# Attention block: first-chunk feature transposes rescheduled and the Vector engine's normalisation steps reordered

A Trainium2 kernel in raw Bass, reviewed for correctness before it was run.

## The reference

~~~python
import numpy as np
import jax
import jax.numpy as jnp
def _softmax(x, axis=-1):
    return jax.nn.softmax(x, axis=axis)
def _gelu(x):
    return jax.nn.gelu(x, approximate=True)
def _silu(x):
    return jax.nn.silu(x)
def _sigmoid(x):
    return jax.nn.sigmoid(x)
def _layernorm(x, axis=-1, eps=1e-05):
    m = jnp.mean(x, axis=axis, keepdims=True)
    v = jnp.var(x, axis=axis, keepdims=True)
    return (x - m) / jnp.sqrt(v + eps)
def _scatter_add(tgt, idx, src, axis=0):
    return tgt.at[idx].add(src)
def _segment_sum(src, seg, n):
    return jax.ops.segment_sum(src, seg, n)
kernel_name = 'mk_macaron_d1_jaxref_r4_05bff1'
def setup_inputs(seed: int=0):
    np.random.seed(seed)
    _w = jnp.asarray
    def _L0_attn_setup():
        import jax, jax.numpy as jnp
        import numpy as np
        B, T, D_MODEL = (2, 256, 256)
        H, DEPTH = (8, 5)
        DH = D_MODEL // H
        key = jax.random.key(seed)
        k_x, k_wp, k_bp, k_wv, k_wo = jax.random.split(key, 5)
        x = jax.random.normal(k_x, (B, T, D_MODEL), dtype=jnp.float32)
        Wp = jax.random.normal(k_wp, (D_MODEL, H * DEPTH), dtype=jnp.float32) * 0.02
        bp = jnp.zeros((H * DEPTH,), dtype=jnp.float32)
        Wv = jax.random.normal(k_wv, (D_MODEL, D_MODEL), dtype=jnp.float32) * 0.02
        Wo = jax.random.normal(k_wo, (D_MODEL, D_MODEL), dtype=jnp.float32) * 0.02
        return {'x': x, 'Wp': Wp, 'bp': bp, 'Wv': Wv, 'Wo': Wo}
    _L0_attn_in = _L0_attn_setup()
    def _L0_ffn_setup():
        import math
        import jax, jax.numpy as jnp
        import numpy as np
        HIDDEN = 256
        INTER = 1024
        EXPERTS = 8
        B, T = (4, 512)
        EPS = 1e-12
        CAP_FACTOR = 1.0
        MIN_CAP = 4
        def layer_norm(x, g, b, eps=EPS):
            m = jnp.mean(x, axis=-1, keepdims=True)
            v = jnp.var(x, axis=-1, keepdims=True)
            return (x - m) * jax.lax.rsqrt(v + eps) * g + b
        def top1_gate(x, wg, capacity):
            logits = x @ wg
            gates = jax.nn.softmax(logits, axis=-1)
            E = wg.shape[-1]
            idx = jnp.argmax(gates, axis=-1)
            mask1 = jax.nn.one_hot(idx, E, dtype=gates.dtype)
            locations = jnp.cumsum(mask1, axis=0) - mask1
            mask1 = mask1 * (locations < capacity).astype(gates.dtype)
            gates1_s = jnp.sum(gates * mask1, axis=-1)
            loc_s = jnp.sum(locations * mask1, axis=-1).astype(jnp.int32)
            loc_oh = jax.nn.one_hot(loc_s, capacity, dtype=gates.dtype)
            combine = gates1_s[:, None, None] * mask1[:, :, None] * loc_oh[:, None, :]
            dispatch = jax.lax.stop_gradient((combine > 0).astype(x.dtype))
            return (combine, dispatch)
        key = jax.random.key(seed)
        ks = jax.random.split(key, 8)
        s = 0.02
        return {'x': jax.random.normal(ks[0], (B, T, HIDDEN), jnp.float32), 'attn_nw': jnp.ones((HIDDEN,), jnp.float32), 'attn_nb': jnp.zeros((HIDDEN,), jnp.float32), 'wg': jax.random.normal(ks[1], (HIDDEN, EXPERTS), jnp.float32) * s, 'inter_w': jax.random.normal(ks[2], (EXPERTS, HIDDEN, INTER), jnp.float32) * s, 'inter_b': jnp.zeros((EXPERTS, INTER), jnp.float32), 'output_w': jax.random.normal(ks[3], (EXPERTS, INTER, HIDDEN), jnp.float32) * s, 'output_b': jnp.zeros((EXPERTS, HIDDEN), jnp.float32), 'res_inter_w': jax.random.normal(ks[4], (HIDDEN, INTER), jnp.float32) * s, 'res_inter_b': jnp.zeros((INTER,), jnp.float32), 'res_output_w': jax.random.normal(ks[5], (INTER, HIDDEN), jnp.float32) * s, 'res_output_b': jnp.zeros((HIDDEN,), jnp.float32), 'res_coef': jax.random.normal(ks[6], (HIDDEN, 2), jnp.float32) * s}
    _L0_ffn_in = _L0_ffn_setup()
    _d = {'L0_attn_x': _L0_attn_in['x'], 'L0_attn_Wp': _L0_attn_in['Wp'], 'L0_attn_bp': _L0_attn_in['bp'], 'L0_attn_Wv': _L0_attn_in['Wv'], 'L0_attn_Wo': _L0_attn_in['Wo'], 'L0_ffn_attn_nw': _L0_ffn_in['attn_nw'], 'L0_ffn_attn_nb': _L0_ffn_in['attn_nb'], 'L0_ffn_wg': _L0_ffn_in['wg'], 'L0_ffn_inter_w': _L0_ffn_in['inter_w'], 'L0_ffn_inter_b': _L0_ffn_in['inter_b'], 'L0_ffn_output_w': _L0_ffn_in['output_w'], 'L0_ffn_output_b': _L0_ffn_in['output_b'], 'L0_ffn_res_inter_w': _L0_ffn_in['res_inter_w'], 'L0_ffn_res_inter_b': _L0_ffn_in['res_inter_b'], 'L0_ffn_res_output_w': _L0_ffn_in['res_output_w'], 'L0_ffn_res_output_b': _L0_ffn_in['res_output_b'], 'L0_ffn_res_coef': _L0_ffn_in['res_coef']}
    _x0 = _d['L0_attn_x']
    _d['L0_attn_x'] = jax.random.normal(jax.random.fold_in(jax.random.key(seed), 1), (2, 2048, 256), dtype=_x0.dtype)
    del _x0
    return _d
def reference(L0_attn_x, L0_attn_Wp, L0_attn_bp, L0_attn_Wv, L0_attn_Wo, L0_ffn_attn_nw, L0_ffn_attn_nb, L0_ffn_wg, L0_ffn_inter_w, L0_ffn_inter_b, L0_ffn_output_w, L0_ffn_output_b, L0_ffn_res_inter_w, L0_ffn_res_inter_b, L0_ffn_res_output_w, L0_ffn_res_output_b, L0_ffn_res_coef):
    def _L0_attn_ref(x, Wp, bp, Wv, Wo):
        import jax, jax.numpy as jnp
        import numpy as np
        B, T, D_MODEL = (2, 256, 256)
        H, DEPTH = (8, 5)
        DH = D_MODEL // H
        Bx, Tx, d = x.shape
        paths = jax.nn.sigmoid(x @ Wp + bp)
        paths = paths.reshape(Bx, Tx, H, DEPTH).transpose(0, 2, 1, 3)
        pq = paths[:, :, :, None, :]
        pk = paths[:, :, None, :, :]
        agree = pq * pk + (1.0 - pq) * (1.0 - pk)
        sim = jnp.cumprod(agree, axis=-1).sum(axis=-1) / DEPTH
        mask = jnp.triu(jnp.ones((Tx, Tx), dtype=bool), k=1)
        sim = jnp.where(mask[None, None], -jnp.inf, sim)
        attn = jax.nn.softmax(sim, axis=-1)
        V = (x @ Wv).reshape(Bx, Tx, H, DH).transpose(0, 2, 1, 3)
        ctx = jnp.einsum('bhqk,bhkd->bhqd', attn, V)
        ctx = ctx.transpose(0, 2, 1, 3).reshape(Bx, Tx, d)
        return ctx @ Wo
    def _L0_ffn_ref(x, attn_nw, attn_nb, wg, inter_w, inter_b, output_w, output_b, res_inter_w, res_inter_b, res_output_w, res_output_b, res_coef):
        import math
        import jax, jax.numpy as jnp
        import numpy as np
        HIDDEN = 256
        INTER = 1024
        EXPERTS = 8
        B, T = (4, 512)
        EPS = 1e-12
        CAP_FACTOR = 1.0
        MIN_CAP = 4
        def layer_norm(x, g, b, eps=EPS):
            m = jnp.mean(x, axis=-1, keepdims=True)
            v = jnp.var(x, axis=-1, keepdims=True)
            return (x - m) * jax.lax.rsqrt(v + eps) * g + b
        def top1_gate(x, wg, capacity):
            logits = x @ wg
            gates = jax.nn.softmax(logits, axis=-1)
            E = wg.shape[-1]
            idx = jnp.argmax(gates, axis=-1)
            mask1 = jax.nn.one_hot(idx, E, dtype=gates.dtype)
            locations = jnp.cumsum(mask1, axis=0) - mask1
            mask1 = mask1 * (locations < capacity).astype(gates.dtype)
            gates1_s = jnp.sum(gates * mask1, axis=-1)
            loc_s = jnp.sum(locations * mask1, axis=-1).astype(jnp.int32)
            loc_oh = jax.nn.one_hot(loc_s, capacity, dtype=gates.dtype)
            combine = gates1_s[:, None, None] * mask1[:, :, None] * loc_oh[:, None, :]
            dispatch = jax.lax.stop_gradient((combine > 0).astype(x.dtype))
            return (combine, dispatch)
        Bx, Tx, M = x.shape
        S = Bx * Tx
        E = wg.shape[-1]
        capacity = max(MIN_CAP, math.ceil(S / E * CAP_FACTOR))
        residual = x.reshape(S, M)
        attn_out = layer_norm(residual, attn_nw, attn_nb)
        combine, dispatch = top1_gate(attn_out, wg, capacity)
        dispatched = jnp.einsum('sec,sm->ecm', dispatch, attn_out)
        h = jax.nn.gelu(jnp.einsum('ecm,emi->eci', dispatched, inter_w) + inter_b[:, None, :], approximate=True)
        expert_out = jnp.einsum('eci,eim->ecm', h, output_w) + output_b[:, None, :]
        moe_out = jnp.einsum('sec,ecm->sm', combine, expert_out)
        rh = jax.nn.gelu(attn_out @ res_inter_w + res_inter_b, approximate=True)
        res_mlp_out = rh @ res_output_w + res_output_b
        coef = jax.nn.softmax(attn_out @ res_coef, axis=-1)
        out = res_mlp_out * coef[:, :1] + moe_out * coef[:, 1:]
        out = out + residual
        return out.reshape(Bx, Tx, M)
    x = L0_attn_x
    x = x + 0.5 * _L0_ffn_ref(_layernorm(x, axis=-1), L0_ffn_attn_nw, L0_ffn_attn_nb, L0_ffn_wg, L0_ffn_inter_w, L0_ffn_inter_b, L0_ffn_output_w, L0_ffn_output_b, L0_ffn_res_inter_w, L0_ffn_res_inter_b, L0_ffn_res_output_w, L0_ffn_res_output_b, L0_ffn_res_coef)
    x = x + _L0_attn_ref(_layernorm(x, axis=-1), L0_attn_Wp, L0_attn_bp, L0_attn_Wv, L0_attn_Wo)
    x = x + 0.5 * _L0_ffn_ref(_layernorm(x, axis=-1), L0_ffn_attn_nw, L0_ffn_attn_nb, L0_ffn_wg, L0_ffn_inter_w, L0_ffn_inter_b, L0_ffn_output_w, L0_ffn_output_b, L0_ffn_res_inter_w, L0_ffn_res_inter_b, L0_ffn_res_output_w, L0_ffn_res_output_b, L0_ffn_res_coef)
    return x
_drawn_inputs = setup_inputs
def setup_inputs(seed=0):
    import zlib
    import numpy as np
    out = dict(_drawn_inputs(seed))
    spreads = {'L0_attn_bp': (0.0, 0.8),
     'L0_ffn_attn_nw': (1.0, 0.6),
     'L0_ffn_attn_nb': (0.0, 0.8),
     'L0_ffn_inter_b': (0.0, 0.8),
     'L0_ffn_output_b': (0.0, 0.8),
     'L0_ffn_res_inter_b': (0.0, 0.769),
     'L0_ffn_res_output_b': (0.0, 0.283)}
    factors = {'L0_attn_Wp': 8.0,
     'L0_attn_Wv': 8.0,
     'L0_attn_Wo': 8.0,
     'L0_ffn_wg': 6.76,
     'L0_ffn_inter_w': 8.0,
     'L0_ffn_output_w': 8.0,
     'L0_ffn_res_coef': 5.495}
    for name, (base, spread) in spreads.items():
        noise = np.random.default_rng([zlib.crc32(name.encode()), seed]).standard_normal(out[name].shape)
        drawn = base * np.exp(spread * noise) if base else spread * noise
        out[name] = jnp.asarray(drawn.astype(out[name].dtype))
    for name, factor in factors.items():
        out[name] = (out[name] * factor).astype(out[name].dtype)
    return out
~~~

## The kernel before

This version passed the check below.

Parts that the change does not touch are left out, as marked.

~~~python
from contextlib import ExitStack
from math import sqrt
import concourse.bass as bass
from concourse import mybir
F32, F32R, F16, I32, U32 = (mybir.dt.float32, mybir.dt.float32r, mybir.dt.float16, mybir.dt.int32,
                            mybir.dt.uint32)
ALU = mybir.AluOpType
ACT = mybir.ActivationFunctionType
AX = mybir.AxisListType.X
P = 128
D = 256
KD = D // P
BATCH, SEQ = 2, 2048
TOKENS = BATCH * SEQ
NT = TOKENS // P
TT = 4
CH = TT * P
NC = TOKENS // CH
INTER = 1024
NK = INTER // P
NE = 8
CAP = TOKENS // NE
assert CAP == CH
NG = NE + 2
LN_EPS, FFN_EPS = 1e-5, 1e-12
H, DEPTH, DH = 8, 5, 32
NF = 2 ** DEPTH
ROW = D + 1
HG = 4
QC = SEQ // CH
MASKED = -30000.0
UP_BANKS, H_RING, HS_RING = 2, 2, 4
AHEAD = 2
# ... lines 34 to 37 left out
def macaron(nc, x, Wp, bp, Wv, Wo, nw, nb, wg, inter_w, inter_b, output_w, output_b,
# ... lines 39 to 41 left out
    slots_in = nc.dram_tensor("slots_in", [2 * TOKENS, ROW], F32).ap()
    moe_rows = nc.dram_tensor("moe_rows", [2 * TOKENS, D], F32).ap()
    with ExitStack() as top:
        def sb(name, shape, dt=F32):
            return top.enter_context(nc.sbuf_tensor(name, shape, dt))
# ... lines 47 to 60 left out
        x_in = [top.enter_context(nc.semaphore(f"x_in{i}")) for i in range(3)]
        constants(nc, mem, wg, res_coef, nw, nb, inter_b, res_inter_b, x_tiles, x_in)
        for layer in range(2):
            with ExitStack() as ffn:
                aT_all = ffn.enter_context(nc.sbuf_tensor(f"aT_all{layer}", [P, KD, TOKENS], F32))
                w_in = [ffn.enter_context(nc.semaphore(f"e{layer}_w_in{i}")) for i in range(2)]
                rows_in = ffn.enter_context(nc.semaphore(f"e{layer}_rows_in"))
                feed = ExpertFeed(nc, aT_all, w_in, rows_in, inter_w, output_w, slots_in)
                dense_block(nc, mem, layer, aT_all, feed, x_tiles if layer == 0 else None, x_in, res_inter_w,
                            res_output_w, res_output_b, slots_in, moe_rows)
                expert_block(nc, mem, layer, feed, output_b, moe_rows)
            if layer == 0:
                attention_block(nc, mem, Wp, bp, Wv, Wo, moe_rows)
            else:
                last_block(nc, mem, moe_rows, out_tiles)
def load_x(nc, mem, sp, x_tiles, x_in, c):
    rows = slice(c * TT, (c + 1) * TT)
    sp.dma_start(mem["x_all"][:, rows, :], x_tiles[:, rows, :]).then_inc(x_in[min(c, 2)], 16)
def constants(nc, mem, wg, res_coef, nw, nb, inter_b, res_inter_b, x_tiles, x_in):
    id32, id16, mask16, before16 = mem["id32"], mem["id16"], mem["mask16"], mem["before16"]
    NV = NE * NK + NK + 2 * KD
    with ExitStack() as ctx:
        rows = ctx.enter_context(nc.sbuf_tensor("vec_rows", [NV, P], F32))
        ids = ctx.enter_context(nc.sbuf_tensor("token_ids", [P, NT], I32))
        ranks = ctx.enter_context(nc.sbuf_tensor("rank_ids", [P, NE], I32))
        vec_ps = ctx.enter_context(nc.psum_tensor("vec_ps", [P, NV], F32))
        loaded = ctx.enter_context(nc.semaphore("c_loaded"))
        filled = ctx.enter_context(nc.semaphore("c_filled"))
        made = ctx.enter_context(nc.semaphore("c_made"))
        turned = ctx.enter_context(nc.semaphore("c_turned"))
# ... lines 91 to 137 left out
class Mlp:
    def __init__(self, nc, ctx, tag):
        def sb(name, shape, dt=F32):
            return ctx.enter_context(nc.sbuf_tensor(f"{tag}_{name}", shape, dt))
        def sem(name):
            return ctx.enter_context(nc.semaphore(f"{tag}_{name}"))
# ... lines 144 to 147 left out
        self.up_ps = [ctx.enter_context(nc.psum_tensor(f"{tag}_up{i}", [P, CH], F32)) for i in range(UP_BANKS)]
        self.down_ps = [ctx.enter_context(nc.psum_tensor(f"{tag}_down{i}", [P, CH], F32)) for i in range(TT)]
        self.side = [ctx.enter_context(nc.psum_tensor(f"{tag}_side{i}", [P, CH], F32)) for i in range(2)]
# ... lines 151 to 157 left out
    def split_x_hi(self, dve, c, source):
        if not (isinstance(c, int) and c == 0):
            dve.wait_ge(self.up_done, c * NK)
        self.nc.vector.tensor_copy(self.x_hi[:], source).then_inc(self.x_hid, 1)
# ... lines 162 to 164 left out
    def up(self, pe, c, k, w1_hi, w1_lo, first):
        nc = self.nc
        if not (first and k < UP_BANKS):
            pe.wait_ge(self.gelu_done, c * NK + (k - UP_BANKS + 1))
        bank = self.up_ps[k % UP_BANKS]
        n = 0
        for w, xs in ((w1_hi, self.x_hi), (w1_lo, self.x_hi), (w1_hi, self.x_lo)):
            if k == 0:
                pe.wait_ge(self.x_hid if xs is self.x_hi else self.x_split, c + 1)
            for kd in range(KD):
                last = nc.tensor.matmul(bank[:], w(kd), xs[:, kd, :], start=(n == 0), stop=(n == 3 * KD - 1))
                n += 1
        last.then_inc(self.up_done, 1)
    def gelu(self, act, c, k, bias, first):
        act.wait_ge(self.up_done, c * NK + (k + 1))
        if not (first and k < H_RING):
            act.wait_ge(self.h_split, c * NK + (k - H_RING + 1))
        if not (first and k < HS_RING):
            act.wait_ge(self.down_done, c * NK + (k - HS_RING + 1))
        for to in (self.h[:, k % H_RING, :], self.h_hi[:, k % HS_RING, :]):
            i = self.nc.scalar.activation(to, self.up_ps[k % UP_BANKS][:], ACT.Gelu_apprx_tanh, bias=bias)
        i.then_inc(self.gelu_done, 1)
    def split_h(self, dve, c, k, first):
        nc = self.nc
        dve.wait_ge(self.gelu_done, c * NK + (k + 1))
        if not (first and k < HS_RING):
            dve.wait_ge(self.down_done, c * NK + (k - HS_RING + 1))
        h, hi, lo = self.h[:, k % H_RING, :], self.h_hi[:, k % HS_RING, :], self.h_lo[:, k % HS_RING, :]
        nc.vector.tensor_tensor(lo, h, hi, ALU.subtract).then_inc(self.h_split, 1)
    def down(self, pe, c, k, w2_hi, w2_lo, first):
        nc = self.nc
        pe.wait_ge(self.h_split, c * NK + (k + 1))
        if k == 0 and not first:
            pe.wait_ge(self.evacuated, c)
        for t in range(TT):
# ... lines 200 to 205 left out
        last.then_inc(self.down_done, 1)
    def tensor_chunk(self, pe, c, weights, first=False, beside=None):
        for s in range(NK + AHEAD):
            if s < NK:
                w1_hi, w1_lo, _, _ = weights(pe, s, True)
                self.up(pe, c, s, w1_hi, w1_lo, first)
            if s >= AHEAD:
                k = s - AHEAD
                _, _, w2_hi, w2_lo = weights(pe, k, False)
                self.down(pe, c, k, w2_hi, w2_lo, first)
                if beside and k in beside:
                    beside[k]()
def split_sems(ctx, nc, tag, names):
    return {n: ctx.enter_context(nc.semaphore(f"{tag}_{n}")) for n in names.split()}
# ... lines 220 to 222 left out
def dense_block(nc, mem, layer, aT_all, feed, x_tiles, x_in, res_w1, res_w2, res_b2, slots_in,
# ... lines 224 to 226 left out
    with ExitStack() as ctx:
        def sb(name, shape, dt=F32):
            return ctx.enter_context(nc.sbuf_tensor(f"{tag}_{name}", shape, dt))
# ... lines 230 to 257 left out
        w_in = [ctx.enter_context(nc.semaphore(f"{tag}_w_in{i}")) for i in range(2)]
        w_hid = [ctx.enter_context(nc.semaphore(f"{tag}_w_hid{i}")) for i in range(2)]
        w_split = [ctx.enter_context(nc.semaphore(f"{tag}_w_split{i}")) for i in range(2)]
        NB = NE * NK + NK
# ... lines 262 to 266 left out
        def _(sp):
            sp.dma_start(raw1, res_w1.rearrange("(k p) n -> p k n", p=P)).then_inc(w_in[0], 16)
            sp.dma_start(raw2, res_w2.rearrange("(k p) n -> p k n", p=P)).then_inc(w_in[1], 16)
            sp.dma_start(b2[:], whole(res_b2, P)).then_inc(s["b2_in"], 16)
            if x_tiles is not None:
                for c in range(2, NC):
                    load_x(nc, mem, sp, x_tiles, x_in, c)
            sp.wait_ge(s["zeros_ready"], 1)
            for rows, width in ((slots_in, ROW),) + (((moe_rows, D),) if x_tiles is not None else ()):
                for i in range(TOKENS // CH):
                    sp.dma_start(rows[i * CH:(i + 1) * CH, :].rearrange("(p a) d -> p a d", a=TT),
# ... lines 278 to 281 left out
        def _(pool):
            nc.gpsimd.memset(zeros[:], 0.0).then_inc(s["zeros_ready"], 1)
            nc.gpsimd.tensor_scalar(y_all[:, :, D], mem["spare"][:], 1.0 - TOKENS, None, ALU.add)
            def norm(a):
                pool.wait_ge(s["var_ready"], a + 1)
# ... lines 287 to 293 left out
            pool.wait_ge(s["scatter_ready"], 1)
            pool.wait_ge(s["zeroed"], 16 * (TOKENS // CH) * (2 if x_tiles is not None else 1))
            for t in range(NT):
                nc.gpsimd.indirect_dma_start(
                    out=slots_in, out_offset=bass.IndirectOffsetOnAxis(ap=scatter_at[:, t:t + 1], axis=0),
                    in_=y_all[:, t, :], in_offset=None).then_inc(s["scattered"], 16)
            pool.wait_ge(s["scattered"], 16 * NT)
        @block.vector
        def _(dve):
            v = nc.vector
            def stats_of(a):
# ... lines 305 to 311 left out
                dve.wait_ge(s["stat_chain"], a * 2 + 2)
                v.tensor_scalar(var[:, 0, :], mv[:, :, 1], LN_EPS, None, ALU.add)
                v.tensor_scalar(var[:, 1, :], mv[:, :, 1], 1.0 + FFN_EPS, FFN_EPS * LN_EPS, ALU.mult,
                                ALU.add).then_inc(s["var_ready"], 1)
            def y_of(a):
                dve.wait_ge(s["rstd_ready"], a + 1)
                if not (isinstance(a, int) and a == 0):
                    dve.wait_ge(s["turned"], a)
                    dve.wait_ge(s["y_kept"], a)
# ... lines 321 to 353 left out
            def rows_T(c):
                return aT_all[:, :, bass.ds(c * CH, CH)]
            def mlp(c, first=False, beside=None, last=False):
                for k in range(NK):
                    if k == NK - 1 and not last:
                        dve.wait_ge(s["aT_ready"], c + 2)
                        m.split_x_hi(dve, c + 1, rows_T(c + 1))
                    m.split_h(dve, c, k, first)
                    if k == NK - 1 and not last:
                        m.split_x_lo(dve, c + 1, rows_T(c + 1))
                    for f in (beside or {}).get(k, ()):
                        f()
                empty(c)
            def norms(c):
# ... lines 368 to 370 left out
                at[0] = [lambda: stats_of(a)]
                if not (isinstance(c, int) and c == 0):
                    at[0].insert(0, lambda: mix_of(p - 1))
                if not (isinstance(c, int) and b == NC):
                    at[4].append(lambda: stats_of(b))
                    at[5] = [lambda: y_of(b)]
# ... lines 377 to 425 left out
            def address():
                link(v.tensor_scalar(keep[:], loc[:], float(CAP), None, ALU.is_lt))
                link(v.tensor_tensor(t1[:], loc[:], base[:], ALU.add))
                link(v.tensor_tensor(t1[:], t1[:], mem["spare"][:], ALU.subtract))
# ... lines 430 to 443 left out
        def _(act):
            def aT_of(a):
                act.wait_ge(s["turned"], a + 1)
                if not (isinstance(a, int) and a == 0):
                    act.wait_ge(s["logits_done"], a)
                for kd in range(KD):
# ... lines 450 to 453 left out
            def th_of(a):
                act.wait_ge(s["dif_ready"], a + 1)
                nc.scalar.activation(th[:], dif[:], ACT.Tanh, scale=0.5).then_inc(s["th_ready"], 1)
            def mlp(c, first=False, beside=None):
                for k in range(NK):
                    m.gelu(act, c, k, b1[k], first)
                    for f in (beside or {}).get(k, ()):
                        f()
            def norms(c):
                p, a, b = c * 2, c * 2 + 1, c * 2 + 2
                at = {3: [lambda: th_of(p)], 4: [lambda: aT_of(a)], 7: [lambda: th_of(a)]}
                if not (isinstance(c, int) and b == NC):
                    at[7].insert(0, lambda: aT_of(b))
                return at
# ... lines 468 to 483 left out
        def _(pe):
            def turn(a):
                pe.wait_ge(s["y_ready"], a + 1)
                if not (isinstance(a, int) and a == 0):
                    pe.wait_ge(s["aT_ready"], a)
                    pe.wait_ge(s["dif_ready"], a)
# ... lines 490 to 508 left out
            def weights(pe, k, is_up, first=False):
                if first and k == 0:
                    pe.wait_ge(w_split[0 if is_up else 1], 1)
                n = slice(k * P, (k + 1) * P)
                return (lambda kd: w1[0][:, kd, n]), (lambda kd: w1[1][:, kd, n]), w2[0][:, k, :], w2[1][:, k, :]
            def norms(c):
                p, a, b = c * 2, c * 2 + 1, c * 2 + 2
                at = {0: lambda: route(p), 2: lambda: turn(a), 4: lambda: route(a)}
                if not (isinstance(c, int) and b == NC):
                    at[6] = lambda: turn(b)
                return at
            turn(0)
            m.tensor_chunk(pe, 0, lambda pe, k, is_up: weights(pe, k, is_up, True), True, norms(0))
            with pe.Fori(1, 3) as c:
# ... lines 523 to 527 left out
W_RING, W_AHEAD = 8, 4
class ExpertFeed:
    WEIGHT_CHUNKS = NC // 2
    ROW_CHUNKS = NC // 2 + -(-TT * ROW // CH)
# ... lines 532 to 541 left out
    def load_weights(self, sp, e, waits):
        HALF = NK // 2
        for half, (sem, value) in enumerate(waits):
            sp.wait_ge(sem, value)
            sp.dma_start(self.raw1[:, half], self.w1_rows[e, :, :, half * HALF * P:(half + 1) * HALF * P]).then_inc(self.w_in[half], 16)
# ... lines 547 to 551 left out
def expert_block(nc, mem, layer, feed, output_b, moe_rows):
    tag = f"e{layer}"
    vecT = mem["vecT"]
    HALF = NK // 2
    with ExitStack() as ctx:
        def sb(name, shape, dt=F32):
            return ctx.enter_context(nc.sbuf_tensor(f"{tag}_{name}", shape, dt))
# ... lines 559 to 569 left out
        NB = NE * NK + NK
# ... lines 571 to 580 left out
        def _(pool):
            def give_back(e, first=False):
# ... lines 583 to 588 left out
                for t in range(TT):
                    nc.gpsimd.indirect_dma_start(
                        out=moe_rows, out_offset=bass.IndirectOffsetOnAxis(ap=to[:, t:t + 1], axis=0),
                        in_=done[:, t, :], in_offset=None).then_inc(s["stored"], 16)
            give_back(0, first=True)
            with pool.Fori(1, NE) as e:
# ... lines 595 to 597 left out
        def _(dve):
# ... lines 599 to 611 left out
            def tokens_of(e):
                dve.wait_ge(feed.rows_in, (e + 1) * 16)
                marks = rows[:, :, D]
                v.tensor_scalar(empty[:], marks, 0.0, None, ALU.is_equal).then_inc(s["token_chain"], 1)
                dve.wait_ge(s["token_chain"], e * 2 + 1)
                v.scalar_tensor_tensor(empty[:], mem["spare"][:, bass.ds(e * TT, TT)], 1.0, empty[:], ALU.add,
# ... lines 618 to 620 left out
            def expert(e, first=False, last=False):
                for k in range(NK):
                    if k == 4:
# ... lines 624 to 627 left out
                        if not last:
                            dve.wait_ge(s["to_ready"], e + 1)
                            tokens_of(e + 1)
                    if k == NK - 1 and not last:
                        dve.wait_ge(s["aT_ready"], e + 2)
                        m.split_x_hi(dve, e + 1, aT[:])
                    m.split_h(dve, e, k, first)
                    if k == NK - 1 and not last:
                        m.split_x_lo(dve, e + 1, aT[:])
                    if not (last and k + W_AHEAD >= NK):
                        if not (first and k + W_AHEAD < W_RING):
                            dve.wait_ge(m.down_done, e * NK + (k + W_AHEAD - W_RING + 1))
                        split_w(e, k + W_AHEAD)
# ... lines 641 to 659 left out
        def _(act):
            def aT_of(e, first=False):
                act.wait_ge(s["turned"], e + 1)
                if not first:
                    act.wait_ge(m.x_split, e)
                for kd in range(KD):
                    i = nc.scalar.activation(aT[:, kd, :], m.side[kd][:], ACT.Identity, bias=shift[kd], scale=gain[kd])
                i.then_inc(s["aT_ready"], 1)
            def expert(e, first=False, last=False):
                for k in range(NK):
                    m.gelu(act, e, k, vecT[:, bass.ds(e * NK + k, 1)], first)
                    if k == 4 and not last:
                        aT_of(e + 1)
            aT_of(0, True)
            expert(0, first=True)
            with act.Fori(1, NE - 1) as e:
                expert(e)
            expert(NE - 1, last=True)
        @block.tensor
        def _(pe):
            def turn(e, first=False):
                pe.wait_ge(feed.rows_in, (e + 1) * 16)
                if not first:
                    pe.wait_ge(s["aT_ready"], e)
                for kd in range(KD):
                    for t in range(TT):
                        i = nc.tensor.transpose(m.side[kd][:, t * P:(t + 1) * P], rows[:, t, kd * P:(kd + 1) * P],
                                                mem["id32"][:])
                i.then_inc(s["turned"], 1)
            def expert(e, first=False, last=False):
                def weights(pe, k, is_up):
                    r = k % W_RING
                    if is_up:
                        pe.wait_ge(s["w_split"], e * NK + (k + 1))
                    return (lambda kd: w1[0][:, r, kd, :]), (lambda kd: w1[1][:, r, kd, :]), w2[0][:, r, :], w2[1][:, r, :]
                m.tensor_chunk(pe, e, weights, first, None if last else {2: lambda: turn(e + 1)})
            turn(0, True)
            expert(0, first=True)
            with pe.Fori(1, NE - 1) as e:
                expert(e)
            expert(NE - 1, last=True)
NP2 = HG // 2
PAIRS = [(c, g, j, hp) for c in range(QC) for g in range(H // HG) for j in range(TT * (c + 1)) for hp in range(NP2)]
P_RING = 4
NPROJ = D + H * DEPTH
V_RING = SEQ // P + 2 * TT
TH_BEHIND = 3
def first_pair(c):
    return next(i for i, q in enumerate(PAIRS) if q[0] == c)
def features_at(k, ahead):
    return {k + h: [("features", ahead, h)] for h in range(H)}
SIDE = [
    {5: [("output", -1, None)], **features_at(8, 1)},
    {5: [("output", -1, None)], 9: [("turn", 1, None)], 11: [("project", 1, None)], **features_at(23, 1)},
    {5: [("output", -1, None)], 9: [("turn", 1, None)], 11: [("project", 1, None)], **features_at(24, 1),
     38: [("turn", 2, None)], 40: [("project", 2, None)]},
    {5: [("output", -1, None)], 22: [("turn", 2, None)], 24: [("project", 2, None)], **features_at(42, 1)},
]
SIDE_FIRST = {0: [("turn", 1, None)], 2: [("project", 1, None)], **features_at(8, 1)}
def combine_rows(nc, mem, dve, moe, came, value, combined, n):
    dve.wait_ge(came, value)
    for t in range(TT):
        i = nc.vector.scalar_tensor_tensor(mem["x_all"][:, n * TT + t, :], moe[:, t, :],
                                           mem["moe_w"][:, bass.ds(n * TT + t, 1)], mem["x_all"][:, n * TT + t, :],
                                           ALU.mult, ALU.add)
    i.then_inc(combined, 1)
def chunk_rows(moe_rows, n, chunks=1):
    return moe_rows[n * chunks * CH:(n + 1) * chunks * CH, :].rearrange("(t p) d -> p t d", p=P)
def attention_block(nc, mem, Wp, bp, Wv, Wo, moe_rows):
    x_all = mem["x_all"]
    with ExitStack() as ctx:
        def sb(name, shape, dt=F32):
            return ctx.enter_context(nc.sbuf_tensor(f"a_{name}", shape, dt))
        def ps(name, shape):
            return ctx.enter_context(nc.psum_tensor(f"a_{name}", shape, F32))
        KT = sb("KT", [P, H, SEQ], F16)
        QT = sb("QT", [P, 2, H, CH], F16)
        V = sb("V", [P, V_RING, D])
        probs = sb("probs", [P, P_RING, 2, CH])
        wvp, wo = sb("wvp", [P, KD, NPROJ]), sb("wo", [P, KD, D])
        bpb = sb("bpb", [P, H * DEPTH])
        moe = sb("moe", [P, 2, TT, D])
        stats, mv = sb("stats", [P, TT, 6]), sb("mv", [P, TT, 2])
        var, rstd = sb("var", [P, TT]), sb("rstd", [P, TT])
        y, yT = sb("y", [P, TT, D]), sb("yT", [P, KD, CH])
        z, th = sb("z", [P, TT, H * DEPTH]), sb("th", [P, TT, H * DEPTH])
        mono, coef = sb("mono", [P, TT * H, NF]), sb("coef", [P, NF])
        feat, hl = sb("feat", [P, TT * H, NF]), sb("hl", [P, TT * H, 2, NF], F16)
        Kf, Qf = sb("Kf", [P, TT * H, 4 * NF], F16), sb("Qf", [P, TT * H, 4 * NF], F16)
        cc, dd = sb("cc", [P, H // HG, CH]), sb("dd", [P, H // HG, CH])
        rr = sb("rr", [P, CH])
        ctxn = sb("ctxn", [P, H // HG, CH])
        S = [ps(f"S{i}", [P, 2, CH]) for i in range(2)]
        cx = [ps(f"cx{i}", [P, CH]) for i in range(2)]
        misc = [ps(f"misc{i}", [P, CH]) for i in range(2)]
        s = split_sems(ctx, nc, "a", "w_in chain combined var_ready rstd_ready y_ready turned yT_ready proj_done "
                       "proj_read th_ready f_ready fT_done feat_read s_done exp_done pv_done "
                       "norm_chain ctx_ready wo_done added coef_ready f_ready_chain")
        moe_in = [ctx.enter_context(nc.semaphore(f"a_moe_in{i}")) for i in range(2)]
        cx_free = [ctx.enter_context(nc.semaphore(f"a_cx_free{i}")) for i in range(NP2)]
        block = ctx.enter_context(nc.Block())
        NPAIR = len(PAIRS)
        def v_tile(n, t):
            return (n * TT + t) % V_RING
        def side(n):
            return {k: [w for w in what if 0 <= n + w[1] < NC] for k, what in
                    (SIDE_FIRST if n == 0 else SIDE[n % QC]).items()}
        @block.sync
        def _(sp):
            def load_moe(n):
                sp.dma_start(moe[:, n % 2, :, :], chunk_rows(moe_rows, n)).then_inc(moe_in[n % 2], 16)
            load_moe(0)
            sp.dma_start(wvp[:, :, 0:D], Wv.rearrange("(k p) n -> p k n", p=P)).then_inc(s["w_in"], 16)
            sp.dma_start(wvp[:, :, D:NPROJ], Wp.rearrange("(k p) n -> p k n", p=P)).then_inc(s["w_in"], 16)
# ... lines 774 to 789 left out
        def _(pe):
            def turn(n, _):
                pe.wait_ge(s["y_ready"], n + 1)
                if n % QC >= 2:
                    pe.wait_ge(s["added"], n - 1)
                elif n % QC == 1 and n > 1:
                    pe.wait_ge(s["added"], n - 2)
                elif n:
# ... lines 798 to 802 left out
                i.then_inc(s["turned"], 1)
            def project(n, _):
                pe.wait_ge(s["yT_ready"], n + 1)
                if n == 0:
# ... lines 807 to 814 left out
            def turn_features(n, h):
                if h == 0:
                    pe.wait_ge(s["f_ready"], n + 1)
                if h >= 2:
                    pe.wait_ge(s["feat_read"], n * H + (h - 1))
                elif n % QC == 1 and n > 1:
                    pe.wait_ge(s["added"], n - 1)
                else:
                    later = 1 if n and n % QC == 0 else 0
                    pe.wait_ge(s["proj_read"], (n + later) * TT + (3 + h))
                bank = misc[h % 2][:].bitcast(F16)
                for of, f in enumerate((Kf, Qf)):
                    for t in range(TT):
                        at = of * CH + t * P
                        i = nc.tensor.transpose(bank[:, at:at + P], f[:, t * H + h, :], mem["id16"][:])
                i.then_inc(s["fT_done"], 1)
            def output(n, _):
                pe.wait_ge(s["ctx_ready"], (n + 1) * 2)
                c, more = n % QC, n + 2 < NC
                if n == NC - 1:
                    pe.wait_ge(s["added"], n)
                elif c == QC - 2 and more:
                    pe.wait_ge(s["proj_read"], (n + 3) * TT)
                else:
                    pe.wait_ge(s["feat_read"], (n + 2) * H)
                for t in range(TT):
# ... lines 841 to 844 left out
            def scores(b, p):
                c, g, j, hp = PAIRS[p]
                lo = max(j - TT * c, 0) * P
                if p == first_pair(c):
                    pe.wait_ge(s["feat_read"], (b * QC + c + 1) * H)
                if b * NPAIR + p >= 2:
                    pe.wait_ge(s["exp_done"], b * NPAIR + (p - 1))
# ... lines 852 to 860 left out
            def contexts(b, p):
                c, g, j, hp = PAIRS[p]
                n = b * QC + c
                lo = max(j - TT * c, 0) * P
                pe.wait_ge(s["exp_done"], b * NPAIR + (p + 1))
                if j == 0 and (n, g) != (0, 0):
                    pe.wait_ge(cx_free[hp], n * 2 + g)
                flags = dict(start=(j == 0), stop=(j == TT * (c + 1) - 1))
                for what in range(2):
                    for i in range(2):
                        h = g * HG + hp * 2 + i
                        q = 32 * (i + 2 * (what ^ hp))
                        w = mem["ones32"][:] if what else V[:, v_tile(b * QC, j), h * DH:(h + 1) * DH]
                        last = nc.tensor.matmul(cx[hp][q:q + DH, lo:CH], w, probs[:, p % P_RING, i, lo:CH], **flags)
                last.then_inc(s["pv_done"], 1)
            do = dict(turn=turn, project=project, features=turn_features, output=output)
            turn(0, None)
            project(0, None)
            for h in range(H):
                turn_features(0, h)
            scores(0, 0)
            for n in range(NC):
                b, c = n // QC, n % QC
                at, p0, steps = side(n), first_pair(c), 4 * TT * (c + 1)
                for k in range(steps):
# ... lines 886 to 891 left out
                if n + 1 < NC:
                    scores((n + 1) // QC, first_pair((n + 1) % QC))
            output(NC - 1, None)
        @block.scalar
        def _(act):
# ... lines 897 to 913 left out
            for n in range(NC):
                at = side(n)
                for k in range(4 * TT * (n % QC + 1)):
                    exps(n // QC, first_pair(n % QC) + k)
                    for what, ahead, _ in at.get(k - 1, ()):
                        if what == "turn":
                            yT_of(n + ahead)
                    for what, ahead, _ in at.get(k - TH_BEHIND, ()):
                        if what == "project":
                            th_of(n + ahead)
        @block.vector
        def _(dve):
            v = nc.vector
            CHAIN, FCHAIN = 2, DEPTH + 3
            def rows_of(n):
# ... lines 929 to 937 left out
                dve.wait_ge(s["chain"], n * CHAIN + 2)
                v.tensor_scalar(var[:], mv[:, :, 1], LN_EPS, None, ALU.add).then_inc(s["var_ready"], 1)
                dve.wait_ge(s["rstd_ready"], n + 1)
                if n:
# ... lines 942 to 946 left out
            def read_projection(n):
                if n == 0:
                    dve.wait_ge(s["w_in"], 64)
                for t in range(TT):
                    dve.wait_ge(s["proj_done"], n * TT + (t + 1))
                    v.tensor_copy(V[:, v_tile(n, t), :], misc[t % 2][:, 0:D])
                    v.tensor_tensor(z[:, t, :], misc[t % 2][:, D:NPROJ], bpb[:], ALU.add).then_inc(s["proj_read"], 1)
            def features(n):
                dve.wait_ge(s["th_ready"], n + 1)
                if n == 0:
                    dve.wait_ge(s["coef_ready"], 1)
                else:
                    dve.wait_ge(s["fT_done"], n * H)
                k = [0]
                def link(i):
                    k[0] += 1
                    i.then_inc(s["f_ready_chain"], 1)
                    dve.wait_ge(s["f_ready_chain"], n * FCHAIN + k[0])
                thv = th[:].rearrange("p t (h d) -> p (t h) d", d=DEPTH)
                for d in range(DEPTH):
                    w = 2 ** d
                    link(v.tensor_tensor(mono[:, :, w:2 * w], mono[:, :, 0:w],
                                         thv[:, :, d:d + 1].to_broadcast([P, TT * H, w]), ALU.mult))
                link(v.tensor_tensor(feat[:], mono[:], coef[:].unsqueeze(1).to_broadcast([P, TT * H, NF]), ALU.mult))
                link(v.tensor_copy(hl[:, :, 0, :], feat[:]))
                link(v.tensor_tensor(hl[:, :, 1, :], feat[:], hl[:, :, 0, :], ALU.subtract))
                assert k[0] == FCHAIN
                both = hl[:].rearrange("p n a f -> p n (a f)").unsqueeze(2).to_broadcast([P, TT * H, 2, 2 * NF])
                v.tensor_copy(Kf[:].rearrange("p n (r f) -> p n r f", r=2), both)
                for a in range(2):
                    i = v.tensor_copy(Qf[:].rearrange("p n (a r f) -> p n a r f", a=2, r=2)[:, :, a],
                                      hl[:, :, a, :].unsqueeze(2).to_broadcast([P, TT * H, 2, NF]))
                i.then_inc(s["f_ready"], 1)
            def read_features(n):
                c = n % QC
                for h in range(H):
                    dve.wait_ge(s["fT_done"], n * H + (h + 1))
                    bank = misc[h % 2][:].bitcast(F16)
                    v.tensor_copy(KT[:, h, c * CH:(c + 1) * CH], bank[:, 0:CH])
                    v.tensor_copy(QT[:, c % 2, h, :], bank[:, CH:2 * CH]).then_inc(s["feat_read"], 1)
            def read_contexts(n, g):
                b, c = n // QC, n % QC
                last = max(i for i, q in enumerate(PAIRS) if q[:2] == (c, g))
                h = P // 2
                for hp in range(NP2):
                    dve.wait_ge(s["pv_done"], b * NPAIR + (last - NP2 + 1 + hp + 1))
                    own, other = slice(hp * h, hp * h + h), slice(h - hp * h, P - hp * h)
                    v.tensor_copy(dd[own, g, :], cx[hp][other, :])
                    v.tensor_copy(cc[own, g, :], cx[hp][own, :]).then_inc(cx_free[hp], 1)
            def divide(n, g):
                k = n * 2 + g
                for hp in range(NP2):
                    dve.wait_ge(cx_free[hp], k + 1)
                v.reciprocal(rr[:], dd[:, g, :]).then_inc(s["norm_chain"], 1)
                dve.wait_ge(s["norm_chain"], k + 1)
                v.tensor_tensor(ctxn[:, g, :], cc[:, g, :], rr[:], ALU.mult).then_inc(s["ctx_ready"], 1)
            def add_output(n):
                dve.wait_ge(s["wo_done"], n + 1)
                for i in range(2):
                    rows = x_all[:, n * TT + 2 * i:n * TT + 2 * i + 2, :]
                    last = v.tensor_tensor(rows, rows, misc[i][:].rearrange("p (t d) -> p t d", d=D), ALU.add)
                last.then_inc(s["added"], 1)
            rows_of(0)
            rows_of(1)
            read_projection(0)
            features(0)
            read_features(0)
            for n in range(NC):
                c, next_batch = n % QC, n + 2 < NC
                if n == 0:
                    read_projection(1)
                    features(1)
                elif c == 0:
                    add_output(n - 1)
                elif c < QC - 1:
                    rows_of(n + 1)
                    add_output(n - 1)
                    read_projection(n + 1)
                    if c > 1:
                        features(n + 1)
                else:
                    add_output(n - 1)
                    if next_batch:
                        features(n + 1)
                        rows_of(n + 2)
                        read_projection(n + 2)
                read_contexts(n, 0)
                if c == 1:
                    features(n + 1)
                if c < QC - 1:
                    read_features(n + 1)
                    divide(n, 0)
                else:
                    divide(n, 0)
                    if next_batch:
                        read_features(n + 1)
                        features(n + 2)
                if c == QC - 2 and next_batch:
                    rows_of(n + 2)
                    read_projection(n + 2)
                read_contexts(n, 1)
                divide(n, 1)
            add_output(NC - 1)
def last_block(nc, mem, moe_rows, out_tiles):
    with ExitStack() as ctx:
        moe = ctx.enter_context(nc.sbuf_tensor("l_moe", [P, NT, D], F32))
        moe_in = [ctx.enter_context(nc.semaphore(f"l_moe_in{n}")) for n in range(NC // 2)]
        combined = ctx.enter_context(nc.semaphore("l_combined"))
        stored = ctx.enter_context(nc.semaphore("l_stored"))
        block = ctx.enter_context(nc.Block())
        @block.scalar
        def _(act):
            for n in range(NC // 2):
                act.dma_start(moe[:, n * 2 * TT:(n + 1) * 2 * TT, :], chunk_rows(moe_rows, n, 2)).then_inc(moe_in[n], 16)
        @block.vector
        def _(dve):
            for n in range(NC):
                combine_rows(nc, mem, dve, moe[:, n * TT:(n + 1) * TT, :], moe_in[n // 2], 16, combined, n)
        @block.sync
        def _(sp):
            for n in range(NC):
                sp.wait_ge(combined, n + 1)
                rows = slice(n * TT, (n + 1) * TT)
                sp.dma_start(out_tiles[:, rows, :], mem["x_all"][:, rows, :]).then_inc(stored, 16)
            sp.wait_ge(stored, 16 * NC)
_INS = ["L0_attn_x", "L0_attn_Wp", "L0_attn_bp", "L0_attn_Wv", "L0_attn_Wo", "L0_ffn_attn_nw", "L0_ffn_attn_nb",
        "L0_ffn_wg", "L0_ffn_inter_w", "L0_ffn_inter_b", "L0_ffn_output_w", "L0_ffn_output_b",
        "L0_ffn_res_inter_w", "L0_ffn_res_inter_b", "L0_ffn_res_output_w", "L0_ffn_res_output_b", "L0_ffn_res_coef"]
def kernel(**inputs):
    import numpy as _np
    import concourse.bacc as _bacc
    from concourse import mybir as _mybir
    from concourse.bass_utils import run_bass_kernel_spmd as _run
    nc = _bacc.Bacc("TRN2", target_bir_lowering=False, num_devices=1)
    arrays, args = {}, []
    for name in _INS:
        a = _np.ascontiguousarray(inputs[name])
        arrays[f"in_{name}"] = a
        args.append(nc.dram_tensor(f"in_{name}", a.shape, _mybir.dt.from_np(a.dtype), kind="ExternalInput").ap())
    args.append(nc.dram_tensor("out_0", (BATCH, SEQ, D), _mybir.dt.from_np(_np.dtype("float32")),
                               kind="ExternalOutput").ap())
    macaron(nc, *args)
    r = _run(nc, [arrays], core_ids=[0])
    return r.results[0]["out_0"]
~~~

## The change

The change shortens the Vector engine's critical path in the attention block. For the first query chunk it drains the group-0 context banks before building the next chunk's features, and it moves the matching TensorE transposes to steps 13 to 15. In the short chunks (`c <= 1`) both normalisations wait until both head groups' contexts have left PSUM, so the banks come free sooner. In the longer chunks the group-0 normalisation now runs before the feature reads.

~~~diff
--- before.py
+++ after.py
@@ -714,9 +714,10 @@
     {5: [("output", -1, None)], 9: [("turn", 1, None)], 11: [("project", 1, None)], **features_at(24, 1),
      38: [("turn", 2, None)], 40: [("project", 2, None)]},
     {5: [("output", -1, None)], 22: [("turn", 2, None)], 24: [("project", 2, None)], **features_at(42, 1)},
 ]
-SIDE_FIRST = {0: [("turn", 1, None)], 2: [("project", 1, None)], **features_at(8, 1)}
+SIDE_FIRST = {0: [("turn", 1, None)], 2: [("project", 1, None)],
+              **{13 + i: [("features", 1, h) for h in heads] for i, heads in enumerate(((0, 1), (2, 3), (4, 5, 6, 7)))}}
 def combine_rows(nc, mem, dve, moe, came, value, combined, n):
     dve.wait_ge(came, value)
     for t in range(TT):
         i = nc.vector.scalar_tensor_tensor(mem["x_all"][:, n * TT + t, :], moe[:, t, :],
@@ -1014,9 +1015,8 @@
             for n in range(NC):
                 c, next_batch = n % QC, n + 2 < NC
                 if n == 0:
                     read_projection(1)
-                    features(1)
                 elif c == 0:
                     add_output(n - 1)
                 elif c < QC - 1:
                     rows_of(n + 1)
@@ -1030,22 +1030,22 @@
                         features(n + 1)
                         rows_of(n + 2)
                         read_projection(n + 2)
                 read_contexts(n, 0)
-                if c == 1:
+                if c == 1 or n == 0:
                     features(n + 1)
-                if c < QC - 1:
+                if c > 1:
+                    divide(n, 0)
+                if c < QC - 1 or next_batch:
                     read_features(n + 1)
-                    divide(n, 0)
-                else:
-                    divide(n, 0)
-                    if next_batch:
-                        read_features(n + 1)
-                        features(n + 2)
+                if c == QC - 1 and next_batch:
+                    features(n + 2)
                 if c == QC - 2 and next_batch:
                     rows_of(n + 2)
                     read_projection(n + 2)
                 read_contexts(n, 1)
+                if c <= 1:
+                    divide(n, 0)
                 divide(n, 1)
             add_output(NC - 1)
 def last_block(nc, mem, moe_rows, out_tiles):
     with ExitStack() as ctx:
~~~

## The check

The check is the build for the chip, then a run in the instruction-level simulator with its race detector on. The run must end, and the outputs must be finite and agree with the reference within bounds. The ways it can end:

A. it passes
B. a data race: two accesses to the same memory (SBUF, PSUM or DRAM) that nothing orders, a PSUM bank conflict among them
C. a semaphore race: a wait that different increments can meet, or an increment or clear that is not ordered with a wait and can change what the wait sees
D. deadlock or hang: instructions wait on each other for ever, whether the build finds the cycle, the simulator stops, or the run times out
E. NaN or inf turns up in an output or on the way
F. wrong values: finite, but they differ from the reference by more than the check allows
G. a read of memory that was never written or still holds another tile's data, or an access out of bounds
H. the build refuses the kernel: no space, an operand or instruction that the hardware rules do not allow, or a check of the builder such as low-precision accumulation
I. the chip stops the program with an error

## The review, before the run

**Transpose schedule, n = 0.** There are 16 steps, so keys 13, 14 and 15 all run.
- At step 13, heads 0 and 1 need `f_ready` 2 and `proj_read` 7 and 8. `read_projection(1)` brings `proj_read` to 8.
- Heads 2 to 7 need `feat_read` 9 to 14. `read_features(1)` supplies each of these after the transpose two heads earlier, so a `misc` bank is never rewritten before it is read.
- `scores` for chunk 1 needs `feat_read` 16, and all eight heads are issued by step 15.

**Deadlock.** DVE now runs `read_contexts(0, 0)` before `features(1)`.
- It needs `pv_done` 7 and 8, which come from steps 6 and 7.
- `features(1)` needs `th_ready` 2, which ACT issues after `exps` 5, and `fT_done` 8.
- None of these depends on step 13.
- PE's group-1 start waits for `cx_free` 1, which now arrives earlier. Chunk 1's start needs `cx_free` 2, which does not depend on `divide`.
- `output(0)` needs `ctx_ready` 2 at step 5 of chunk 1, after both divides. No cycle found.

**Call coverage.**
- `features(1)` still runs once, through `c == 1 or n == 0`.
- `read_features(n + 1)` runs for n = 0 to 6; at n = 7 `next_batch` is false.
- `features(5)` still runs at n = 3, after `read_features(4)`.
- The order of `f_ready_chain` counts is unchanged.

**z and th.** `features(1)` still waits for `th_ready` before `read_projection(2)` rewrites `z`. Safe.

**cc, dd and ctxn across chunks.** `add_output(n-1)` waits for `wo_done`, and PE's `output` waits for both `ctx_ready` increments. The previous chunk's divides are therefore finished before `read_contexts(n, 0)` writes again. Safe.

**cx_free counts.** A late `divide(n, 0)` waits for 2n+1 when the value may already be 2n+2. All increments of each semaphore come from DVE copies in order, so this is harmless.

**rr: the place that deserves the least trust.** `rr` is one `[P, CH]` buffer shared by both groups. `divide` ends with `v.tensor_tensor(ctxn[:, g, :], cc[:, g, :], rr[:], ALU.mult)`, which increments only `ctx_ready`. DVE never waits on `ctx_ready` itself.

In the old order, `read_contexts(n, 1)` sat between the two divides. Its copies come after the group-0 multiply in the DVE queue. The second divide's wait `dve.wait_ge(cx_free[hp], k + 1)` therefore also showed that the multiply had finished.

In the new order for `c <= 1`, `divide(n, 0)` and `divide(n, 1)` are adjacent. For n = 0:
1. Both `cx_free` semaphores reach 2 from copies issued before either divide.
2. `reciprocal` writes `rr`, `norm_chain` becomes 1, and the multiply starts reading `rr`.
3. `divide(0, 1)` waits for `cx_free` >= 2, which those older copies already satisfy.
4. The second `reciprocal` overwrites `rr`. No wait separates it from the multiply's read. `norm_chain` 1 covers only the first reciprocal.

The same happens at n = 1, 4 and 5. For `c > 1`, `read_contexts(n, 1)` still intervenes and the order holds.

This is a write after read on one engine. The Trainium skill's "VectorE: DVE Perf Modes" page says the per-op drain is not a data-visibility fence and that an op that is not held starts early, though its measured failures are reads after writes. In-order streaming may keep the values right on silicon, but a detector that orders accesses by semaphores has nothing here to use. Elsewhere the visible code waits in such places: `dve.wait_ge(s["to_ready"], e + 1)` before `tokens_of(e + 1)` looks like a DVE self-wait that protects `token`. No uncovered same-engine reuse is visible in the passing version.

**Numerics, shapes, space.** Arithmetic, buffers and dtypes are unchanged.

The main doubt is whether the detector accepts same-engine write after read.

A 0.31, B 0.60, C 0.02, D 0.03, E 0.01, F 0.01, G 0.01, H 0.005, I 0.005.

Forecast: B.

## The result

The version failed with a data race.

~~~text
RaceCondition: Single-core race (core 0)
WRITE(a_rr) without proper synchronization with prior op READ(a_rr) which is DVE instruction #884, but this WRITE is only synchronized with DVE instructions through #883.
Prior Instruction I-8573 : DVE TensorTensor wait:S[a_norm_chain]>=1 out=[dt.float32@a_ctxn_set:[[1024, 128], [1, 512]]] in=[dt.float32@a_cc_set:[[1024, 128], [1, 512]], dt.float32@a_rr_set:[[512, 128], [1, 512]]] op=AluOpType.mult  update:S[a_ctx_ready]++1
Current Instruction I-8576 : DVE Reciprocal wait:S[a_cx_free1]>=2 out=[dt.float32@a_rr_set:[[512, 128], [1, 512]]] in=[dt.float32@a_dd_set+512:[[1024, 128], [1, 512]]]  update:S[a_norm_chain]++1
~~~

## The repair

A later version passed the same check. Against the failing version:

~~~diff
--- before.py
+++ after.py
@@ -992,18 +992,20 @@
                 for hp in range(NP2):
                     dve.wait_ge(s["pv_done"], b * NPAIR + (last - NP2 + 1 + hp + 1))
                     own, other = slice(hp * h, hp * h + h), slice(h - hp * h, P - hp * h)
                     v.tensor_copy(dd[own, g, :], cx[hp][other, :])
                     v.tensor_copy(cc[own, g, :], cx[hp][own, :]).then_inc(cx_free[hp], 1)
             def divide(n, g):
                 k = n * 2 + g
                 for hp in range(NP2):
                     dve.wait_ge(cx_free[hp], k + 1)
+                if k:
+                    dve.wait_ge(s["ctx_ready"], k)
                 v.reciprocal(rr[:], dd[:, g, :]).then_inc(s["norm_chain"], 1)
                 dve.wait_ge(s["norm_chain"], k + 1)
                 v.tensor_tensor(ctxn[:, g, :], cc[:, g, :], rr[:], ALU.mult).then_inc(s["ctx_ready"], 1)
             def add_output(n):
                 dve.wait_ge(s["wo_done"], n + 1)
                 for i in range(2):
                     rows = x_all[:, n * TT + 2 * i:n * TT + 2 * i + 2, :]
                     last = v.tensor_tensor(rows, rows, misc[i][:].rearrange("p (t d) -> p t d", d=D), ALU.add)
                 last.then_inc(s["added"], 1)
~~~

## Why

**The fault.** `rr` is one `[P, CH]` buffer that both head groups use. Each call of `divide` writes it with `v.reciprocal(rr[:], dd[:, g, :])` and then reads it with `v.tensor_tensor(ctxn[:, g, :], cc[:, g, :], rr[:], ALU.mult)`. That multiply increments only `ctx_ready`, and in the failing version no DVE instruction before the next reciprocal waits on `ctx_ready`.

Nothing in `divide` ordered the next reciprocal after this multiply. That order came from the calling sequence. In the passing version `read_contexts(n, 1)` stood between `divide(n, 0)` and `divide(n, 1)`. Its copies come after the group-0 multiply in DVE order, and the `cc` copies carry `.then_inc(cx_free[hp], 1)`. When `divide(n, 1)` waited with `dve.wait_ge(cx_free[hp], k + 1)`, the copy that met the wait was younger than the multiply, so the multiply was covered too.

The change moved `divide(n, 0)` behind `read_contexts(n, 1)` under `if c <= 1:`, directly before `divide(n, 1)`. The same wait now names copies that are older than the multiply.

**The message, counted out.**
1. The prior instruction waits for `S[a_norm_chain]>=1`, which is `k + 1` with k = 0. It is the multiply of n = 0, g = 0.
2. The current instruction waits for `S[a_cx_free1]>=2`, so k = 1. Its input is `a_dd_set+512`, the second group. It is the reciprocal of n = 0, g = 1.
3. The DVE order leading up to it at n = 0 is the four copies of `read_contexts(0, 1)`, then reciprocal, multiply, reciprocal. Those copies already bring both `cx_free` semaphores to 2.
4. The newest DVE completion that a wait has proved is the first reciprocal, through `norm_chain` 1. This agrees with "only synchronized with DVE instructions through #883", with the multiply being #884. That #883 is the reciprocal is inferred from the code; the message does not name it.

By the same code, n = 1, 4 and 5 have the same gap. The report stops at the first, so those trips are not shown.

**The repair.** The added lines are `if k:` and `dve.wait_ge(s["ctx_ready"], k)` before the reciprocal. Only the multiply increments `ctx_ready` in the code shown, once per call, and `divide` runs in the order k = 0, 1, 2 and so on. A count of k therefore means that multiplies 0 to k−1 have completed, and the last of them is the last reader of `rr`. This is a true ordering on the reader's own completion, so it cures the fault and does not merely quiet the check.

It cannot deadlock. The awaited multiply is earlier in the same DVE order, and its own `norm_chain` wait is met by the reciprocal before it. PE's `pe.wait_ge(s["ctx_ready"], (n + 1) * 2)` is a threshold wait, and the extra waiter does not disturb it. For `c > 1`, and for every even k, the younger `cx_free` copies already give the order, so the new wait is redundant there.

**What has nothing to do with it.** The new `SIDE_FIRST` entries, the move of `features(1)`, the merged `read_features(n + 1)` and the earlier `divide(n, 0)` for `c == 2` all remain in the version that passed. Putting `read_contexts(n, 1)` back between the two divides, or giving each group its own `rr`, should also remove the race (not run).

The evidence does not show whether the failing version's values would have been wrong.

## On a chip

This is not settled by anything shown. The skill page "VectorE: DVE Perf Modes" says a Vector instruction that is not held starts before the previous one has drained, and by its model this reciprocal is not held, since all the operands start in partition quadrant 0. The wrong data that page measures between two consecutive instructions is stale reads after writes, though, and if both instructions stream `rr` in the same element order the older read may well stay ahead of the younger write.

## The review in hindsight

The review was right, in both the letter and the place. The deciding step was to ask which instruction's increment meets each wait, and where that instruction stands relative to the hazard. It wrote that `cx_free` >= 2 is one "which those older copies already satisfy" and that "`norm_chain` 1 covers only the first reciprocal". The tool's report names that same pair at n = 0: the group-0 multiply reading `a_rr` and the group-1 reciprocal writing it.

It also explained why the old order passed, by noting that the copies of `read_contexts(n, 1)` were younger than the multiply. That made the finding a consequence of the reordering and not a complaint that would equally have condemned the version that passed.

The 0.31 left on A rested on whether the detector objects to a write after a read on one engine. The run answers that it does. The review said openly that this was its doubt, and it kept the checker's view apart from the chip's. There is no real flaw in the argument.

## What to carry to other kernels

When calls on one engine are reordered, redo the ordering of every scratch buffer they share, including reuse on that same engine. For each wait, find the instruction whose increment meets it: if that instruction stands before the last reader on the reader's engine, the wait does not show that the reader has finished. A wait whose code did not change can lose its protection when its producer moves to the other side of the hazard. The race detector here rejected an unordered write after read between two DVE instructions, and in this kernel a wait on the reader's own completion semaphore cured it.
